# Group norm, eight-head attention with projection, then a second gamma-scaled attention layer

A Trainium2 kernel in raw Bass, and a series of changes to it. Each change is traced through the code, then its result is given.

Every engine runs the same plans in turn: a prologue, a first batch, a `Fori` loop of steady batches, a last batch and an epilogue. A plan is a list of slots whose entries, apart from those in `NO_BANK`, share three PSUM banks of `work`; the PE fills them in plan order and raises `s_w`, and the scalar or vector engine reads them and raises `s_wa` or `s_wd`. `QK` results are split by `HL` into `part_hi` and `part_lo`, and DMA copies stack those parts into `qs` and `ks`, counted by `s_stack`. Row maxima go through `mpart`, `mcol` and `mrow` into two extra rows of `qs`, which meet rows of ones in `ks`. Exponentials go to `probs`, products collect in `pv`, and the sums in `rec` normalise `attn` before the projection and the second layer.

## The inputs

The reference program's inputs, by name, type and shape:

~~~text
x: float32 [8, 256, 32, 32]
L0_conv_gn_w: float32 [256]
L0_conv_gn_b: float32 [256]
L0_conv_qkv_w: float32 [768, 256]
L0_conv_qkv_b: float32 [768]
L0_conv_proj_w: float32 [256, 256]
L0_conv_proj_b: float32 [256]
L1_conv_Wq: float32 [32, 256]
L1_conv_Wk: float32 [32, 256]
L1_conv_Wv: float32 [256, 256]
L1_conv_gamma: float32 [1]
~~~

## The kernel

This version passes the check below. Parts that the changes do not touch are left out, as marked.

~~~python
from contextlib import ExitStack
import concourse.bass as bass
from concourse import mybir
F32 = mybir.dt.float32
F32R = mybir.dt.float32r
I32 = mybir.dt.int32
ACT = mybir.ActivationFunctionType
ALU = mybir.AluOpType
AX = mybir.AxisListType
P = 128
B, C, T = 8, 256, 1024
KT = C // P
HEADS, CH = 8, 32
GROUPS = 2
GH = HEADS // GROUPS
HALF = T // 2
SB = T // P
QUARTER = T // 4
EPS = 1e-5
NEWTON = 3
SCALE = float(CH) ** -0.25
HI_HI_LO = 3 * CH
ROWS = HI_HI_LO + 2
L0_UNITS, L1_UNITS = 64, 8
SLOTS = L0_UNITS + L1_UNITS
STACK_DMAS = 6 * GH
PRING = 6
L1_AT = 48
PIECES, PIECES1 = 4, 2
PIECE = HALF // PIECES
def spread(plan, start, end, entries):
    for i, e in enumerate(entries):
        plan[start + i * (end - start) // len(entries)].append(e)
def max_entries(g, c):
    return [("M", g, c, j, tb, h) for j in range(GH) for tb in range(4) for h in range(2)] + [("MC", g, c), ("T", g, c)]
def plan_of(kind):
    plan = [[] for _ in range(SLOTS)]
    before, after = kind != "first", kind in ("first", "steady")
    chunk = {(g, c): max_entries(g, c) for g in range(GROUPS) for c in range(2)}
    maxima1 = [("M1", tb, h) for tb in range(SB) for h in range(2)] + [("MC1",), ("T1",)]
    qk = [[("QK", t, g, n) if n < 2 else ("HL", t, g) for t in range(2) for n in range(3)] for g in range(GROUPS)]
    early = 16
    def sums(g, c, at):
        plan[at].append(("SUM", g, c))
        for p in range(PIECES):
            plan[at + 1 + p].append(("R", g, c, p))
    def sums1():
        for c in range(4):
            at = L1_AT + 4 + 2 * c
            plan[at].append(("SUM1", c))
            for p in range(PIECES1):
                plan[at + 1 + p].append(("R1", c, p))
    if kind == "prologue":
        plan[0] = [("BN", 0), ("BN", 1), ("AGG",), ("G1",), ("G2",), ("NORM",), ("H", 0), ("H", 1)]
        plan[1] = qk[0]
        plan[2] = [e for e in qk[1] if e[0] == "QK"]
        plan[3] = chunk[0, 0] + [("HL", 0, 1), ("HL", 1, 1)]
        spread(plan, 4, 8, [("VT", 0, q) for q in range(2)] + [("PB",)])
        spread(plan, 4, 8, chunk[0, 1][:early])
        return plan
    if kind != "first":
        plan[0] += [("A", 3, 0), ("A", 3, 1)]
    if kind == "epilogue":
        plan[2] += [("P", m, 0) for m in range(KT)] + [("QK1", 0), ("VT1", 0), ("VT1", 1)]
        sums(1, 1, 3)
        plan[8] += [("P", m, 1) for m in range(KT)] + [("QK1", 1), ("VT1", 2), ("VT1", 3)] + maxima1
        sums1()
        return plan
    if before:
        sums(1, 1, 2)
        spread(plan, 7, 13, [("P", m, n) for n in range(2) for m in range(KT)] + [("QK1", n) for n in range(2)])
        spread(plan, 28, 29, [("VT1", 0)])
        spread(plan, 33, 47, [("VT1", q) for q in range(1, 4)])
    spread(plan, 3, 7, [("VT", 1, q) for q in range(2)])
    if after:
        for at, e in ((10, ("BN", 0)), (12, ("BN", 1)), (14, ("AGG",)), (15, ("G1",)), (16, ("G2",)), (17, ("NORM",)),
                      (19, ("H", 0)), (20, ("H", 1))):
            plan[at].append(e)
        spread(plan, 24, 36, [e for e in qk[0] if e[0] == "QK"])
        spread(plan, 34, 38, [("HL", t, 0) for t in range(2)])
        spread(plan, 58, 64, qk[1][:3])
        spread(plan, 64, 70, qk[1][3:])
        spread(plan, 42, 43, [("VT", 0, 0)])
        spread(plan, 57, 58, [("VT", 0, 1)])
    for ci, n in enumerate((14, 30, 46)):
        for pair in range(2):
            plan[n + 1 + pair].append(("A", ci, pair))
    sums(0, 0, 18)
    sums(0, 1, 35)
    sums(1, 0, 50)
    if before:
        sums1()
    spread(plan, 0, 9, chunk[0, 1][early:])
    spread(plan, 9, 27, chunk[1, 0])
    if before:
# ... lines 96 to 101 left out
NO_BANK = ("MC", "MC1", "BN", "AGG", "NORM", "H", "HL", "A", "R", "R1")
SCALAR_USES = ("QK", "VT", "VT1", "SUM", "SUM1")
def attention(nc, x, qkv_wT, qkv_b, gn_w, gn_b, proj_wT, proj_b, wqT, wkT, wvT, gamma, ident_in, gavg_in, out):
# ... lines 105 to 114 left out
    def w_base(kind, b, user="w"):
        n = size[user]
        if kind == "prologue":
            return 0
        if kind == "first":
            return n["prologue"]
        steady = n["prologue"] + n["first"] - n["steady"]
        if kind == "epilogue":
            return steady + n["steady"] * (B - 1) + n["last"]
        return n["steady"] * b + steady
    with ExitStack() as ctx:
        def sb(name, shape, dt=F32):
            return ctx.enter_context(nc.sbuf_tensor(name, shape, dt))
        def sem(name):
            return ctx.enter_context(nc.semaphore(name))
# ... lines 130 to 180 left out
        st = ctx.enter_context(nc.psum_tensor("st", [P, 2, T], F32))
        work = ctx.enter_context(nc.psum_tensor("work", [P, 3, HALF], F32))
        pv = ctx.enter_context(nc.psum_tensor("pv", [P, HALF], F32))
        s_norm_const = sem("s_norm_const")
        s_const = sem("s_const")
        s_ones = sem("s_ones")
        s_x = sem("s_x")
        s_y = sem("s_y")
        s_stats = sem("s_stats")
        s_rsqrt = sem("s_rsqrt")
        s_h = sem("s_h")
        s_w = sem("s_w")
        s_wd = sem("s_wd")
        s_wa = sem("s_wa")
        s_part = sem("s_part")
        s_scaled = sem("s_scaled")
        s_hi = sem("s_hi")
        s_hi1 = sem("s_hi1")
        s_stack = [sem(f"s_stack{g}") for g in range(GROUPS)]
        s_soft = sem("s_soft")
        s_stack1 = sem("s_l1_stack")
        s_mc = [[sem(f"s_mc{g}{c}") for c in range(2)] for g in range(GROUPS)]
        s_mhi = [[sem(f"s_mhi{g}{c}") for c in range(2)] for g in range(GROUPS)]
        s_mrow = [[sem(f"s_mrow{g}{c}") for c in range(2)] for g in range(GROUPS)]
        s_mc1 = sem("s_mc1")
        s_mhi1 = sem("s_mhi1")
        s_mrow1 = sem("s_mrow1")
        s_st0 = sem("s_st0")
        s_st1 = sem("s_st1")
        s_exp0 = sem("s_exp0")
        s_exp1 = sem("s_exp1")
        s_pv0 = sem("s_pv0")
# ... lines 213 to 226 left out
        L1_CHUNK = L1_AT // 16
        def wait_used(eng, e, kind, b):
            if e[0] in SCALAR_USES:
                eng.wait_ge(s_wa, w_base(kind, b, "a") + turn[kind][e])
            else:
                eng.wait_ge(s_wd, w_base(kind, b, "d") + turn[kind][e])
        def unit_use(n):
            if L1_AT <= n < L1_AT + L1_UNITS:
                return 1, n - L1_AT
            return 0, (n if n < L1_AT else n - L1_UNITS)
        def wait_unit_done(eng, sem0, sem1, n, b):
            layer, i = unit_use(n)
            if layer:
                eng.wait_ge(sem1, L1_UNITS * (b - 1) + i + 1)
            else:
                eng.wait_ge(sem0, L0_UNITS * b + i + 1)
        def wait_added(eng, i, b):
            ci, blk, pair = i // 16, i % 16 // 2, i % 2
            if blk == SB - 1:
                eng.wait_ge(s_addv, 8 * b + 2 * ci + pair + 1)
            else:
                eng.wait_ge(s_add0, ADDS0 * b + 12 * ci + 2 * (max(blk, 1) - 1) + pair + 1)
        def last_slot(ci):
            return 16 * ci + 15 + (L1_UNITS if ci >= L1_CHUNK else 0)
        def slots_of(kind):
            if kind == "prologue":
                return []
            if kind == "epilogue":
                return list(range(L1_AT, L1_AT + L1_UNITS))
            return [n for n in range(SLOTS) if kind != "first" or not L1_AT <= n < L1_AT + L1_UNITS]
        def stack_rows(eng, g, t, rows=(0, 1, 2), done=None):
            stack = (qs, ks)[t][g]
            hi, lo = part_hi[:, t, :].bitcast(F32), part_lo[:, t, :]
            for r in rows:
                src = ((hi, hi, lo) if t == 0 else (hi, lo, hi))[r]
                for j in range(GH):
                    eng.dma_start(stack[CH * r:CH * (r + 1), j, :].bitcast(F32),
                                  src[CH * j:CH * (j + 1), :]).then_inc(done or s_stack[g], 16)
        def run_steps(eng, step):
            step("prologue", -1)
            step("first", 0)
            with eng.Fori(1, B - 1) as b:
                step("steady", b)
            step("last", B - 1)
            step("epilogue", B)
        block = ctx.enter_context(nc.Block())
        @block.sync
        def _(sp):
            for k in range(KT):
                sp.dma_start(xa[:, k, :], x_v[0, :, k, :]).then_inc(s_x, 16)
            for dst, src in ((gavg[:, :], gavg_in), (gnw[:, :], gn_w), (gnb[:, :], gn_b), (qkvb[:, :], qkv_b)):
                sp.dma_start(dst, src).then_inc(s_norm_const, 16)
            for dst, src in ((wqkv[:, :, :], qkv_wT.rearrange("(k p) o -> p k o", p=P)),
                             (ident[:, :], ident_in),
                             (wproj[:, :, :], proj_wT.rearrange("(k p) o -> p k o", p=P)),
                             (wqk1[:, :, 0:CH], wqT.rearrange("(k p) o -> p k o", p=P)),
                             (wqk1[:, :, CH:2 * CH], wkT.rearrange("(k p) o -> p k o", p=P)),
                             (wv1[:, :, :], wvT.rearrange("(k p) o -> p k o", p=P)),
                             (projb[:, :], proj_b), (gam[:, :], gamma)):
                sp.dma_start(dst, src).then_inc(s_const, 16)
            for c in range(4):
                sp.sem_inc(s_out[c], 16)
            def max_rows(g, c, kind, b):
                wait_used(sp, ("T", g, c), kind, b)
                for part in range(2):
                    r = HI_HI_LO + part
                    for j in range(GH):
                        dst = qs[g][r:r + 1, j, c * HALF:(c + 1) * HALF].bitcast(F32).rearrange("o (t x) -> o t x", x=P)
                        sp.dma_start(dst, mrow[g][c][4 * j:4 * j + 4, part, :].bitcast(F32)).then_inc(s_mrow[g][c], 16)
            def step(kind, b):
                if kind == "prologue":
                    sp.wait_ge(s_hi, 1)
                    stack_rows(sp, 0, 0, (0,))
                    sp.wait_ge(s_part, 1)
                    stack_rows(sp, 0, 0, (2,))
                    sp.wait_ge(s_hi, 2)
                    stack_rows(sp, 0, 1, (0,))
                    sp.wait_ge(s_part, 2)
                    stack_rows(sp, 0, 1, (1,))
                    max_rows(0, 0, kind, b)
                    return
                if kind != "epilogue":
                    sp.wait_ge(s_wd, w_base(kind, b, "d"))
                    sp.wait_ge(s_part, 4 * b + 4)
                    for t in range(2):
                        stack_rows(sp, 1, t)
                if kind in ("first", "steady"):
                    sp.wait_ge(s_h, KT * (b + 1))
                    for k in range(KT):
                        sp.dma_start(xa[:, k, :], x_v[b + 1, :, k, :]).then_inc(s_x, 16)
                if kind == "first":
                    sp.dma_start(y[:, :, :], x_v[0]).then_inc(s_y, 16)
                if kind != "epilogue":
                    max_rows(0, 1, kind, b)
                if kind == "epilogue" or kind == "last" or kind == "steady":
                    wait_used(sp, ("QK1", 1), kind, b)
                    hi, lo = h[:, 0, :], h[:, 1, :]
                    for stack, p0, rows in ((qs1, 0, (hi, hi, lo)), (ks1, CH, (hi, lo, hi))):
                        for r, src in enumerate(rows):
                            sp.dma_start(stack[CH * r:CH * (r + 1), :].bitcast(F32), src[p0:p0 + CH, :]).then_inc(s_stack1, 16)
                if kind != "epilogue":
                    max_rows(1, 0, kind, b)
                if kind in ("first", "steady"):
                    sp.wait_ge(s_part, 4 * b + 6)
                    for t in range(2):
                        stack_rows(sp, 0, t)
                if kind != "first":
                    wait_used(sp, ("T1",), kind, b)
                    for part in range(2):
                        r = HI_HI_LO + part
                        dst = qs1[r:r + 1, :].bitcast(F32).rearrange("o (t x) -> o t x", x=P)
                        sp.dma_start(dst, mrow1[:, part, :].bitcast(F32)).then_inc(s_mrow1, 16)
                if kind != "epilogue":
                    max_rows(1, 1, kind, b)
                if kind != "first":
                    for c in range(4):
                        sp.wait_ge(s_done1, 4 * PIECES1 * (b - 1) + PIECES1 * (c + 1))
                        sp.dma_start(out_v[b - 1, :, :, c * QUARTER:(c + 1) * QUARTER],
                                     raw1[:, c, :, :]).then_inc(s_out[c], 16)
                if kind in ("steady", "last"):
                    sp.dma_start(y[:, :, :], x_v[b]).then_inc(s_y, 16)
                if kind in ("first", "steady"):
                    max_rows(0, 0, kind, b)
# ... lines 350 to 353 left out
        def _(pe):
# ... lines 355 to 383 left out
            def product_l0(n, b):
                _, i = unit_use(n)
                g, blk = i // 32, i % 16 // 2
                wait_unit_done(pe, s_exp0, s_exp1, n, b)
                for j in range(GH):
                    last = mm(pv[CH * j:CH * (j + 1), :], vt[:, blk, g * P + CH * j:g * P + CH * (j + 1)],
                              probs[:, (n - 1 + j // 2) % PRING, (j % 2) * HALF:(j % 2 + 1) * HALF],
                              start=(blk == 0), stop=(blk == SB - 1), tile_position=(0, CH * j))
                last.then_inc(s_pv0, 1)
            def pv_free(ci, kind, b):
                if ci == L1_CHUNK and kind != "first":
                    pe.wait_ge(s_copy1, 4 * b)
                elif ci > 0 or kind != "first":
                    pe.wait_ge(s_copy0, 4 * b + ci)
            def product_l1(n, kind, b, between):
                _, i = unit_use(n)
                wait_unit_done(pe, s_exp0, s_exp1, n, b)
                if i == 0:
                    pe.wait_ge(s_copy0, 4 * B if kind == "epilogue" else 4 * b + L1_CHUNK)
                elif i % 2 == 0:
                    pe.wait_ge(s_copy1, 4 * (b - 1) + i // 2)
# ... lines 405 to 414 left out
            def fill_bank(e, kind, b):
# ... lines 416 to 423 left out
                if what == "M":
                    _, g, c, j, tb, half = e
                    if (j, tb, half) == (0, 0, 0) and c == 0:
                        pe.wait_ge(s_stack[g], 16 * STACK_DMAS * (b + (2 if g == 0 else 1)))
                    t0 = c * HALF + tb * P
                    last = mm(bank, qs[g][0:HI_HI_LO, j, t0:t0 + P], ks[g][0:HI_HI_LO, j, half * HALF:(half + 1) * HALF],
# ... lines 430 to 436 left out
                elif what == "T":
                    _, g, c = e
                    pe.wait_ge(s_mc[g][c], b + (2 if (g, c) == (0, 0) else 1))
                    last = nc.tensor.transpose(bank[0:16, 0:P], mcol[:, :], ident[:, :])
                elif what == "T1":
# ... lines 442 to 486 left out
                elif what == "QK":
                    _, t, g, n = e
                    if (t, g, n) == (0, 0, 0):
                        pe.wait_ge(s_h, KT * (b + 2))
                        if kind == "prologue":
                            pe.wait_ge(s_const, 16 * 8)
                            pe.wait_ge(s_ones, 4)
                    col = t * C + g * P
                    for k in range(KT):
# ... lines 496 to 505 left out
            def step(kind, b):
                units = slots_of(kind)
                for n, entries in enumerate(plans[kind]):
                    entries = [e for e in entries if e[0] not in NO_BANK]
                    if n in units:
                        scores_by_key(n, kind, b)
                    if L1_AT + 2 <= n < L1_AT + 2 + L1_UNITS and n - 2 in units:
                        if n == L1_AT + 2:
                            wait_used(pe, ("VT1", 3), kind, b)
                        product_l1(n - 2, kind, b, entries)
                        continue
                    for e in entries:
                        fill_bank(e, kind, b)
                    if n == 1 and kind not in ("prologue", "first"):
                        product_l0(SLOTS - 1, b - 1)
                    elif n % 2 and n - 3 in units and unit_use(n - 2)[0] == 0:
                        ci = unit_use(n - 2)[1] // 16
                        if unit_use(n - 2)[1] % 16 == 1:
                            pv_free(ci, kind, b)
                            if ci == 2:
                                wait_used(pe, ("VT", 1, 1), kind, b)
                            elif ci == 0 and kind == "first":
                                wait_used(pe, ("VT", 0, 1), "prologue", b - 1)
                        product_l0(n - 2, b)
            run_steps(pe, step)
        @block.scalar
        def _(act):
            def exponentials(n, kind, b):
                layer, i = unit_use(n)
                if layer:
                    act.wait_ge(s_st1, L1_UNITS * (b - 1) + i + 1)
                else:
                    act.wait_ge(s_st0, L0_UNITS * b + i + 1)
                prev = n - PRING
                if kind == "first" and L1_AT <= prev < L1_AT + L1_UNITS:
                    prev -= -(-(prev - L1_AT + 1) // PRING) * PRING
                if kind == "epilogue" and n < L1_AT + PRING:
                    act.wait_ge(s_pv0, 32 * B)
                    act.wait_ge(s_addv, 8 * B)
                elif prev >= 0:
                    pl, pi = unit_use(prev)
                    if pl:
                        act.wait_ge(s_pv1, L1_UNITS * (b - 1) + pi + 1)
                        act.wait_ge(s_add1, ADDS1 * (b - 1) + 3 * (pi // 2) + 1)
                    else:
                        act.wait_ge(s_pv0, 32 * b + pi // 2 + 1)
                        wait_added(act, pi, b)
                elif kind != "first":
                    act.wait_ge(s_pv0, 32 * b + 1 + prev // 2)
                    wait_added(act, L0_UNITS + prev, b - 1)
                nc.scalar.activation(probs[:, n % PRING, :], st[:, n % 2, :], ACT.Exp).then_inc(s_exp1 if layer else s_exp0, 1)
            def use_bank(e, kind, b):
                i = place[kind][e]
                bank = work[:, i % 3, :]
                if e[0] == "QK" and e[3] == 0:
                    if kind == "prologue" and e == ("QK", 0, 0, 0):
                        act.wait_ge(s_scaled, 1)
                    if e[2] == 1 and kind == "prologue":
                        pass
                    elif e[1] == 0 and e[2] == 1:
                        act.wait_ge(s_stack[0], 16 * STACK_DMAS * (b + 2))
                    elif e[1] == 0 and kind != "prologue":
                        act.wait_ge(s_stack[1], 16 * STACK_DMAS * (b + 1))
                elif e == ("VT", 1, 0) and kind != "first":
                    act.wait_ge(s_pv0, 32 * b)
                elif e[0] == "SUM":
                    n = (4 * (b - 1) if e[1:] == (1, 1) else 4 * b) + 2 * e[1] + e[2]
                    if kind != "first" or e[1:] != (0, 0):
                        act.wait_ge(s_norm, PIECES * n)
                elif e[0] == "SUM1":
                    if e[1] >= 2:
                        act.wait_ge(s_done1, PIECES1 * (4 * (b - 1) + e[1] - 1))
                act.wait_ge(s_w, w_base(kind, b) + i + 1)
                if e[0] == "SUM":
                    last = nc.scalar.copy(rec[:, :], bank)
                elif e[0] == "SUM1":
                    last = nc.scalar.copy(rec1[:, e[1] % 2, :], bank[:, 0:QUARTER])
                elif e[0] == "QK":
                    _, t, g, n = e
                    dst = attn if kind == "prologue" and g == 1 else part_lo
                    last = nc.scalar.activation(dst[:, t, n * HALF:(n + 1) * HALF], bank, ACT.Identity,
                                                bias=qkbs[:, 2 * t + g:2 * t + g + 1], scale=SCALE)
                elif e[0] == "VT":
                    _, g, q = e
                    last = nc.scalar.copy(vt[:, 4 * q:4 * q + 4, g * P:(g + 1) * P], bank.rearrange("p (s c) -> p s c", s=4))
                else:
                    last = nc.scalar.copy(vt1[:, 2 * e[1]:2 * e[1] + 2, :], bank.rearrange("p (s c) -> p s c", s=2))
                last.then_inc(s_wa, 1)
            def step(kind, b):
                units = slots_of(kind)
                for n, entries in enumerate(plans[kind]):
                    if n in units:
                        exponentials(n, kind, b)
                    for e in entries:
                        if e[0] in SCALAR_USES:
                            use_bank(e, kind, b)
                        elif e[0] == "H":
                            act.wait_ge(s_stats, 6 * (b + 2))
                            if e[1] == 0 and kind != "prologue":
                                act.wait_ge(s_w, w_base(kind, b) + place[kind][("VT", 1, 1)] + 1)
                                if kind != "first":
                                    act.wait_ge(s_stack1, 96 * b)
                            nc.scalar.activation(h[:, e[1], :], xa[:, e[1], :], ACT.Identity, bias=aff_b[:, e[1]:e[1] + 1],
                                                 scale=aff_a[:, e[1]:e[1] + 1]).then_inc(s_h, 1)
                    if kind == "prologue":
                        continue
                    if L1_AT + 2 <= n < L1_AT + 2 + L1_UNITS and n % 2 and n - 2 in units:
                        c = (n - L1_AT - 3) // 2
                        act.wait_ge(s_pv1, L1_UNITS * (b - 1) + 2 * c + 2)
                        act.wait_ge(s_out[c], 16 * b)
                        nc.scalar.copy(raw1[:, c, :, :], pv[:, :].rearrange("p (m t) -> p m t", m=KT)).then_inc(s_copy1, 1)
                    ci = 3 if n == 1 and kind != "first" else {last_slot(c) + 2: c for c in range(3)}.get(n, -1)
                    if ci >= 0 and (kind != "epilogue" or ci == 3):
                        bb = b - 1 if ci == 3 else b
                        act.wait_ge(s_pv0, 32 * bb + 8 * (ci + 1))
                        if ci == 0 and kind != "first":
                            act.wait_ge(s_w, w_base(kind, b) + place[kind][("P", KT - 1, 1)] + 1)
                        nc.scalar.copy(attn[:, ci // 2, (ci % 2) * HALF:(ci % 2 + 1) * HALF], pv[:, :]).then_inc(s_copy0, 1)
            run_steps(act, step)
        @block.gpsimd
        def _(pool):
            pool.memset(ones[:, :], 1.0).then_inc(s_ones, 1)
            for i, rows in enumerate((ks[0][HI_HI_LO:ROWS, :, :], ks[1][HI_HI_LO:ROWS, :, :], ks1[HI_HI_LO:ROWS, :])):
                pool.wait_ge(s_ones, i + 1)
                pool.memset(rows.bitcast(F32), 1.0).then_inc(s_ones, 1)
            def step(kind, b):
                if kind == "prologue":
                    for t, r in ((0, 1), (1, 2)):
                        pool.wait_ge(s_hi, t + 1)
                        stack_rows(pool, 0, t, (r,), s_soft)
                    pool.wait_ge(s_soft, 16 * 2 * GH)
                    pool.sem_inc(s_stack[0], 16 * 2 * GH)
                    return
                base = w_base(kind, b)
                for n in slots_of(kind):
                    layer, i = unit_use(n)
                    if layer:
                        c = i // 2
                        if i % 2 == 0:
                            continue
                        pool.wait_ge(s_exp1, L1_UNITS * (b - 1) + i + 1)
                        if c:
                            pool.wait_ge(s_w, base + place[kind][("SUM1", c - 1)] + 1)
                        a0 = ADDS1 * (b - 1) + 3 * c
                        pool.tensor_tensor(acc1, probs[:, (n - 1) % PRING, :], probs[:, n % PRING, :],
                                           ALU.add).then_inc(s_add1, 1)
                        pool.wait_ge(s_add1, a0 + 1)
                        pool.tensor_tensor(acc1[:, 0:HALF], acc1[:, 0:HALF], acc1[:, HALF:T], ALU.add).then_inc(s_add1, 1)
                        pool.wait_ge(s_add1, a0 + 2)
                        pool.tensor_tensor(acc1[:, 0:QUARTER], acc1[:, 0:QUARTER], acc1[:, QUARTER:HALF],
                                           ALU.add).then_inc(s_add1, 1)
                        continue
                    ci, blk, pair = i // 16, i % 16 // 2, i % 2
                    if blk in (0, SB - 1):
                        continue
                    pool.wait_ge(s_exp0, L0_UNITS * b + i + 1)
                    if blk == 1 and pair == 0:
                        if ci == 0 and kind != "first":
                            pool.wait_ge(s_w, base)
                        elif ci == 1 and kind != "first":
                            pool.wait_ge(s_w, base + place[kind][("SUM", 1, 1)] + 1)
                        elif ci == 3 and kind != "first":
                            pool.wait_ge(s_w, base + place[kind][("SUM1", 3)] + 1)
                        elif ci >= 2:
                            pool.wait_ge(s_w, base + place[kind][("SUM", 0, ci - 2)] + 1)
                    a = acc[:, ci % 2, pair, :]
                    if blk > 1:
                        wait_added(pool, i - 2, b)
                    first = probs[:, (n - 2) % PRING, :] if blk == 1 else a
                    pool.tensor_tensor(a, first, probs[:, n % PRING, :], ALU.add).then_inc(s_add0, 1)
            run_steps(pool, step)
        @block.vector
        def _(dve):
            def use_bank(e, kind, b):
                base = w_base(kind, b)
                i = place[kind][e]
                if e[0] == "M" and e[3:] == (0, 0, 0):
                    g, c = e[1:3]
                    if g == c == 0 and kind != "prologue":
                        dve.wait_ge(s_mc[1][1], b + 1)
                    elif (g, c) == (0, 1):
                        dve.wait_ge(s_mc[0][0], b + 2)
                    elif g:
                        dve.wait_ge(s_mc[g - 1 + c][1 - c], b + 1)
                dve.wait_ge(s_w, base + i + 1)
                bank = work[:, i % 3, :]
                what = e[0]
                if what == "M":
                    _, g, c, j, tb, half = e
                    last = dve.reduce_max(mpart[:, 4 * j + tb, half:half + 1], bank, AX.X)
                elif what == "M1":
                    _, tb, half = e
                    last = dve.reduce_max(mpart1[:, tb, half:half + 1], bank, AX.X)
                elif what in ("T", "T1"):
                    if what == "T":
                        _, g, c = e
                        ahead = 1 if (g, c) == (0, 0) else 0
                        rows, src, done, hi_done, n = (mrow[g][c], bank[0:16, 0:P], s_mrow[g][c], s_mhi[g][c], b + ahead)
                        if kind not in ("prologue", "first") or (kind == "first" and ahead):
                            dve.wait_ge(done, 128 * n)
                    else:
                        rows, src, hi_done, n = mrow1, bank[0:SB, 0:P], s_mhi1, b - 1
                    dve.tensor_scalar(rows[:, 0, :], src, -1.0, None, ALU.mult).then_inc(hi_done, 1)
                    dve.wait_ge(hi_done, n + 1)
                    last = dve.scalar_tensor_tensor(rows[:, 1, :], src, -1.0, rows[:, 0, :].bitcast(F32),
                                                    ALU.mult, ALU.subtract)
                elif what == "P":
                    _, m, n = e
                    if (m, n) == (0, 0):
                        dve.wait_ge(s_y, 16 * b)
                    yy = y[:, m, n * HALF:(n + 1) * HALF]
                    last = dve.scalar_tensor_tensor(yy, bank, outb[:, m:m + 1], yy, ALU.add, ALU.add)
                elif what == "QK1":
                    n = e[1]
                    src = bank[0:2 * CH, :]
                    hi = h[0:2 * CH, 0, n * HALF:(n + 1) * HALF]
                    dve.tensor_copy(hi.bitcast(F32R), src).then_inc(s_hi1, 1)
                    dve.wait_ge(s_hi1, 2 * (b - 1) + n + 1)
                    last = dve.tensor_tensor(h[0:2 * CH, 1, n * HALF:(n + 1) * HALF].bitcast(F32R), src, hi, ALU.subtract)
                elif what == "PB":
                    dve.wait_ge(s_const, 16 * 8)
                    last = dve.tensor_tensor(outb[:, :], bank[:, 0:KT], projb[:, :], ALU.add)
                elif what == "G1":
                    n = 6 * (b + 1)
                    dve.tensor_copy(mu[:, :], bank[:, 0:KT])
                    dve.tensor_tensor(dev[:, :], mv[:, :, 0], bank[:, 0:KT], ALU.subtract).then_inc(s_stats, 1)
                    dve.wait_ge(s_stats, n + 2)
                    dve.tensor_tensor(dev2[:, :], dev[:, :], dev[:, :], ALU.mult).then_inc(s_stats, 1)
                    dve.wait_ge(s_stats, n + 3)
                    last = dve.tensor_tensor(vpd[:, :], dev2[:, :], mv[:, :, 1], ALU.add)
                elif what == "G2":
                    last = dve.tensor_scalar(var[:, :], bank[:, 0:KT], EPS, None, ALU.add)
                last.then_inc(s_wd, 1)
            def normalize(kind, b):
# ... lines 740 to 742 left out
                k = (2 + 3 * NEWTON) * (b + 1)
                dve.tensor_scalar(half[:, :], var[:, :].bitcast(I32), 1, None, ALU.logical_shift_right).then_inc(s_rsqrt, 1)
                dve.wait_ge(s_rsqrt, k + 1)
                dve.tensor_scalar(rstd[:, :].bitcast(I32), half[:, :], -1.0, float(0x5F3759DF), ALU.mult,
# ... lines 747 to 756 left out
                dve.wait_ge(s_stats, n + 4)
                dve.tensor_tensor(mua[:, :], mu[:, :], aff_a[:, :], ALU.mult).then_inc(s_stats, 1)
                dve.wait_ge(s_stats, n + 5)
                dve.tensor_tensor(aff_b[:, :], gnb[:, :], mua[:, :], ALU.subtract).then_inc(s_stats, 1)
                dve.wait_ge(s_stats, n + 6)
            def own_step(e, kind, b):
                if e[0] == "HL":
                    _, t, g = e
                    k = 4 * (b + 1) + 2 * g + t
                    wait_used(dve, ("QK", t, g, 1), kind, b)
                    if g == 0 and kind != "prologue":
                        dve.wait_ge(s_st0, L0_UNITS * b + 32)
                    src = part_lo
                    if kind == "prologue" and g == 1:
                        src = attn
                        dve.wait_ge(s_stack[0], 16 * STACK_DMAS)
                    dve.tensor_copy(part_hi[:, t, :], src[:, t, :]).then_inc(s_hi, 1)
                    dve.wait_ge(s_hi, k + 1)
                    dve.tensor_tensor(part_lo[:, t, :].bitcast(F32R), src[:, t, :], part_hi[:, t, :].bitcast(F32),
                                      ALU.subtract).then_inc(s_part, 1)
                elif e[0] == "R":
                    _, g, c, p = e
                    n = (4 * (b - 1) if (g, c) == (1, 1) else 4 * b) + 2 * g + c
                    if p == 0:
                        wait_used(dve, ("SUM", g, c), kind, b)
                        dve.wait_ge(s_copy0, n + 1)
                    r = rec[:, p * PIECE:(p + 1) * PIECE]
                    dve.reciprocal(r, r).then_inc(s_rec, 1)
                    dve.wait_ge(s_rec, PIECES * n + p + 1)
                    a = attn[:, g, c * HALF + p * PIECE:c * HALF + (p + 1) * PIECE]
                    dve.tensor_tensor(a, a, r, ALU.mult).then_inc(s_norm, 1)
                elif e[0] == "R1":
# ... lines 789 to 816 left out
                elif e[0] == "A":
                    _, ci, pair = e
                    bb = b - 1 if ci == 3 else b
                    i = 16 * ci + 14 + pair
                    dve.wait_ge(s_exp0, L0_UNITS * bb + i + 1)
# ... lines 822 to 825 left out
                elif e[0] == "MC":
                    _, g, c = e
                    wait_used(dve, ("M", g, c, GH - 1, 3, 1), kind, b)
                    dve.tensor_tensor(mcol[:, :], mpart[:, :, 0], mpart[:, :, 1], ALU.max).then_inc(s_mc[g][c], 1)
                else:
                    wait_used(dve, ("M1", SB - 1, 1), kind, b)
                    dve.tensor_tensor(mcol1[:, :], mpart1[:, :, 0], mpart1[:, :, 1], ALU.max).then_inc(s_mc1, 1)
            def step(kind, b):
                for entries in plans[kind]:
                    for e in entries:
                        if e[0] == "H":
                            continue
                        if e[0] in NO_BANK:
                            own_step(e, kind, b)
                        elif e[0] not in SCALAR_USES:
                            use_bank(e, kind, b)
            s_bn = sem("s_bn")
            dve.wait_ge(s_norm_const, 16 * 4)
            dve.tensor_scalar(qkbs[:, :], qkvb[:, 0:4], SCALE, None, ALU.mult).then_inc(s_scaled, 1)
            run_steps(dve, step)
def kernel(x, L0_conv_gn_w, L0_conv_gn_b, L0_conv_qkv_w, L0_conv_qkv_b, L0_conv_proj_w, L0_conv_proj_b,
           L1_conv_Wq, L1_conv_Wk, L1_conv_Wv, L1_conv_gamma):
    import numpy as np
    import concourse.bacc as bacc
    from concourse.bass_utils import run_bass_kernel_spmd
    def columns(v):
        return np.ascontiguousarray(np.asarray(v).reshape(-1, P).T)
    def parts_first(w):
        w = np.asarray(w)
        return np.swapaxes(w.reshape(HEADS, 3, CH, -1), 0, 1).reshape(3 * C, -1)
    x = np.asarray(x)
    group = np.arange(P) // (C // 32)
# ... lines 858 to 873 left out
    args = [nc.dram_tensor(f"in_{k}", a.shape, mybir.dt.from_np(a.dtype), kind="ExternalInput").ap()
            for k, a in arrays.items()]
    out = nc.dram_tensor("out_0", (B, C, T), F32, kind="ExternalOutput").ap()
# ... lines 877 to 880 left out
~~~

## The check

Each version is built for the chip and then run in the instruction-level simulator with its race detector on. The run must end, and the outputs must be finite and agree with the reference within bounds. A version can fail by a data race (a PSUM bank conflict among them), a semaphore race, a deadlock, NaN or inf, wrong values, a read of memory that it has not written, or a refusal by the build. The simulator fills memory that was never written with NaN and refuses most reads of bytes that still belong to an earlier tile.

## Change 1, to the kernel above

~~~diff
--- before.py
+++ after.py
@@ -53,10 +53,9 @@
     if kind == "prologue":
         plan[0] = [("BN", 0), ("BN", 1), ("AGG",), ("G1",), ("G2",), ("NORM",), ("H", 0), ("H", 1)]
         plan[1] = qk[0]
-        plan[2] = [e for e in qk[1] if e[0] == "QK"]
-        plan[3] = chunk[0, 0] + [("HL", 0, 1), ("HL", 1, 1)]
-        spread(plan, 4, 8, [("VT", 0, q) for q in range(2)] + [("PB",)])
-        spread(plan, 4, 8, chunk[0, 1][:early])
+        plan[2] = [e for e in qk[1] if e[0] == "QK"] + [("VT", 0, q) for q in range(2)] + [("PB",)]
+        plan[3] = chunk[0, 0]
+        plan[4] = [("HL", 0, 1), ("HL", 1, 1)] + chunk[0, 1][:early]
         return plan
     if kind != "first":
         plan[0] += [("A", 3, 0), ("A", 3, 1)]
@@ -299,10 +298,6 @@
                     stack_rows(sp, 0, 0, (0,))
                     sp.wait_ge(s_part, 1)
                     stack_rows(sp, 0, 0, (2,))
-                    sp.wait_ge(s_hi, 2)
-                    stack_rows(sp, 0, 1, (0,))
-                    sp.wait_ge(s_part, 2)
-                    stack_rows(sp, 0, 1, (1,))
                     max_rows(0, 0, kind, b)
                     return
                 if kind != "epilogue":
@@ -608,6 +603,11 @@
                             nc.scalar.activation(h[:, e[1], :], xa[:, e[1], :], ACT.Identity, bias=aff_b[:, e[1]:e[1] + 1],
                                                  scale=aff_a[:, e[1]:e[1] + 1]).then_inc(s_h, 1)
                     if kind == "prologue":
+                        if n == 1:
+                            act.wait_ge(s_hi, 2)
+                            stack_rows(act, 0, 1, (0,))
+                            act.wait_ge(s_part, 2)
+                            stack_rows(act, 0, 1, (1,))
                         continue
                     if L1_AT + 2 <= n < L1_AT + 2 + L1_UNITS and n % 2 and n - 2 in units:
                         c = (n - L1_AT - 3) // 2
~~~

The prologue plan puts `VT` and `PB` before the first maxima and `HL` of the second group after them, and two row blocks of `ks[0]` move from the sync queue to the scalar queue. Two things are to be checked: whether the prologue copies from all queues add exactly `16 * STACK_DMAS` to `s_stack[0]`, and whether the reordered users of `work` keep one bank order without a cycle of waits.

Each `stack_rows` row block is `GH` = 4 copies of 16. Sync issues rows 0 and 2 of `qs[0]`, which is 8 copies or 128. Scalar issues rows 0 and 1 of `ks[0]`, another 128. Gpsimd issues row 1 of `qs[0]` and row 2 of `ks[0]` on `s_soft`, waits for 128 there, and then adds 128 with `pool.sem_inc(s_stack[0], 16 * 2 * GH)`. The sum is 384, equal to `16 * STACK_DMAS`, and each of the six row blocks has one writer.

The PE, scalar and vector engines all walk `plans[kind]` slot by slot, and a reader waits for `base + i + 1` of the same `place`. The scalar engine stops after slot 1 for `s_part` at 2; that needs `("HL", 1, 0)`, which needs `("QK", 1, 0, 1)`, already copied in slot 1. The first maximum in slot 3 waits for 384, whose copies depend on nothing later than slot 1. `HL` in slot 4 waits for slot 2's `QK` and the same 384, and the next chunk's first maximum waits for `s_mc[0][0]` from slot 3. Every wait points backwards, so there is no cycle.

Verdict: it passes the check.

Result: the version passed the check.

## Change 2, on top of change 1

~~~diff
--- before.py
+++ after.py
@@ -555,9 +555,7 @@
                 if e[0] == "QK" and e[3] == 0:
                     if kind == "prologue" and e == ("QK", 0, 0, 0):
                         act.wait_ge(s_scaled, 1)
-                    if e[2] == 1 and kind == "prologue":
-                        pass
-                    elif e[1] == 0 and e[2] == 1:
+                    if e[1] == 0 and e[2] == 1:
                         act.wait_ge(s_stack[0], 16 * STACK_DMAS * (b + 2))
                     elif e[1] == 0 and kind != "prologue":
                         act.wait_ge(s_stack[1], 16 * STACK_DMAS * (b + 1))
@@ -577,8 +575,7 @@
                     last = nc.scalar.copy(rec1[:, e[1] % 2, :], bank[:, 0:QUARTER])
                 elif e[0] == "QK":
                     _, t, g, n = e
-                    dst = attn if kind == "prologue" and g == 1 else part_lo
-                    last = nc.scalar.activation(dst[:, t, n * HALF:(n + 1) * HALF], bank, ACT.Identity,
+                    last = nc.scalar.activation(part_lo[:, t, n * HALF:(n + 1) * HALF], bank, ACT.Identity,
                                                 bias=qkbs[:, 2 * t + g:2 * t + g + 1], scale=SCALE)
                 elif e[0] == "VT":
                     _, g, q = e
~~~

The prologue's `QK` of the second group now writes `part_lo` instead of `attn`, after a scalar-engine wait on `s_stack[0]`. Two things are to be checked: whether the wait on `s_stack[0]` can be met and covers every read of the first group's `part_lo`, and whether the prologue's `HL` of the second group reads the buffer that `QK` filled.

With `b` = -1 the wait is `16 * STACK_DMAS * (b + 2)` = 384. The scalar engine issued its 8 copies at the end of slot 1, sync issues 8, and gpsimd adds 128 after its own 8 have landed. All of them need nothing later than the two `HL` entries of slot 1, so the wait in slot 2 is met. The 24 copies include row 2 of `qs[0]` and row 1 of `ks[0]`, which are the reads of the first group's `part_lo`. This place holds.

The prologue's `HL` for group 1 still sets `src = attn`, then runs `dve.tensor_copy(part_hi[:, t, :], src[:, t, :])` in slot 4. The removed `dst = attn if kind == "prologue" and g == 1 else part_lo` was what filled `attn` there. The scalar copy into `attn` that raises `s_copy0` stands behind `if kind == "prologue":` and its `continue`, and the `R` multiply starts with `sums(0, 0, 18)` of the first batch. The vector engine therefore reads `attn` before its first write. The check refuses that read; a chip would split leftover bytes and lose the `QK` result.

Verdict: it reads memory that it has not written, or goes out of bounds.

Result: the version read memory that it had not written, or went out of bounds.

~~~text
RuntimeError: Attempt to read data for sbuf tensor attn (id: 35) accessed memory that's uninitialized
~~~

## Change 3, on top of change 1

~~~diff
--- before.py
+++ after.py
@@ -53,9 +53,11 @@
     if kind == "prologue":
         plan[0] = [("BN", 0), ("BN", 1), ("AGG",), ("G1",), ("G2",), ("NORM",), ("H", 0), ("H", 1)]
         plan[1] = qk[0]
-        plan[2] = [e for e in qk[1] if e[0] == "QK"] + [("VT", 0, q) for q in range(2)] + [("PB",)]
-        plan[3] = chunk[0, 0]
-        plan[4] = [("HL", 0, 1), ("HL", 1, 1)] + chunk[0, 1][:early]
+        plan[2] = [("VT", 0, q) for q in range(2)] + [("PB",)]
+        plan[3] = chunk[0, 0][:-1]
+        plan[4] = chunk[0, 1][:8]
+        plan[5] = chunk[0, 0][-1:] + qk[1]
+        plan[6] = chunk[0, 1][8:early]
         return plan
     if kind != "first":
         plan[0] += [("A", 3, 0), ("A", 3, 1)]
@@ -196,7 +198,6 @@
         s_hi = sem("s_hi")
         s_hi1 = sem("s_hi1")
         s_stack = [sem(f"s_stack{g}") for g in range(GROUPS)]
-        s_soft = sem("s_soft")
         s_stack1 = sem("s_l1_stack")
         s_mc = [[sem(f"s_mc{g}{c}") for c in range(2)] for g in range(GROUPS)]
         s_mhi = [[sem(f"s_mhi{g}{c}") for c in range(2)] for g in range(GROUPS)]
@@ -253,14 +254,13 @@
             if kind == "epilogue":
                 return list(range(L1_AT, L1_AT + L1_UNITS))
             return [n for n in range(SLOTS) if kind != "first" or not L1_AT <= n < L1_AT + L1_UNITS]
-        def stack_rows(eng, g, t, rows=(0, 1, 2), done=None):
+        def stack_rows(eng, g, t):
             stack = (qs, ks)[t][g]
             hi, lo = part_hi[:, t, :].bitcast(F32), part_lo[:, t, :]
-            for r in rows:
-                src = ((hi, hi, lo) if t == 0 else (hi, lo, hi))[r]
+            for r, src in enumerate((hi, hi, lo) if t == 0 else (hi, lo, hi)):
                 for j in range(GH):
                     eng.dma_start(stack[CH * r:CH * (r + 1), j, :].bitcast(F32),
-                                  src[CH * j:CH * (j + 1), :]).then_inc(done or s_stack[g], 16)
+                                  src[CH * j:CH * (j + 1), :]).then_inc(s_stack[g], 16)
         def run_steps(eng, step):
             step("prologue", -1)
             step("first", 0)
@@ -294,10 +294,8 @@
                         sp.dma_start(dst, mrow[g][c][4 * j:4 * j + 4, part, :].bitcast(F32)).then_inc(s_mrow[g][c], 16)
             def step(kind, b):
                 if kind == "prologue":
-                    sp.wait_ge(s_hi, 1)
-                    stack_rows(sp, 0, 0, (0,))
                     sp.wait_ge(s_part, 1)
-                    stack_rows(sp, 0, 0, (2,))
+                    stack_rows(sp, 0, 0)
                     max_rows(0, 0, kind, b)
                     return
                 if kind != "epilogue":
@@ -555,9 +553,7 @@
                 if e[0] == "QK" and e[3] == 0:
                     if kind == "prologue" and e == ("QK", 0, 0, 0):
                         act.wait_ge(s_scaled, 1)
-                    if e[2] == 1 and kind == "prologue":
-                        pass
-                    elif e[1] == 0 and e[2] == 1:
+                    if e[1] == 0 and e[2] == 1:
                         act.wait_ge(s_stack[0], 16 * STACK_DMAS * (b + 2))
                     elif e[1] == 0 and kind != "prologue":
                         act.wait_ge(s_stack[1], 16 * STACK_DMAS * (b + 1))
@@ -577,8 +573,7 @@
                     last = nc.scalar.copy(rec1[:, e[1] % 2, :], bank[:, 0:QUARTER])
                 elif e[0] == "QK":
                     _, t, g, n = e
-                    dst = attn if kind == "prologue" and g == 1 else part_lo
-                    last = nc.scalar.activation(dst[:, t, n * HALF:(n + 1) * HALF], bank, ACT.Identity,
+                    last = nc.scalar.activation(part_lo[:, t, n * HALF:(n + 1) * HALF], bank, ACT.Identity,
                                                 bias=qkbs[:, 2 * t + g:2 * t + g + 1], scale=SCALE)
                 elif e[0] == "VT":
                     _, g, q = e
@@ -604,10 +599,8 @@
                                                  scale=aff_a[:, e[1]:e[1] + 1]).then_inc(s_h, 1)
                     if kind == "prologue":
                         if n == 1:
-                            act.wait_ge(s_hi, 2)
-                            stack_rows(act, 0, 1, (0,))
                             act.wait_ge(s_part, 2)
-                            stack_rows(act, 0, 1, (1,))
+                            stack_rows(act, 0, 1)
                         continue
                     if L1_AT + 2 <= n < L1_AT + 2 + L1_UNITS and n % 2 and n - 2 in units:
                         c = (n - L1_AT - 3) // 2
@@ -630,11 +623,6 @@
                 pool.memset(rows.bitcast(F32), 1.0).then_inc(s_ones, 1)
             def step(kind, b):
                 if kind == "prologue":
-                    for t, r in ((0, 1), (1, 2)):
-                        pool.wait_ge(s_hi, t + 1)
-                        stack_rows(pool, 0, t, (r,), s_soft)
-                    pool.wait_ge(s_soft, 16 * 2 * GH)
-                    pool.sem_inc(s_stack[0], 16 * 2 * GH)
                     return
                 base = w_base(kind, b)
                 for n in slots_of(kind):
@@ -766,13 +754,9 @@
                     wait_used(dve, ("QK", t, g, 1), kind, b)
                     if g == 0 and kind != "prologue":
                         dve.wait_ge(s_st0, L0_UNITS * b + 32)
-                    src = part_lo
-                    if kind == "prologue" and g == 1:
-                        src = attn
-                        dve.wait_ge(s_stack[0], 16 * STACK_DMAS)
-                    dve.tensor_copy(part_hi[:, t, :], src[:, t, :]).then_inc(s_hi, 1)
+                    dve.tensor_copy(part_hi[:, t, :], part_lo[:, t, :]).then_inc(s_hi, 1)
                     dve.wait_ge(s_hi, k + 1)
-                    dve.tensor_tensor(part_lo[:, t, :].bitcast(F32R), src[:, t, :], part_hi[:, t, :].bitcast(F32),
+                    dve.tensor_tensor(part_lo[:, t, :].bitcast(F32R), part_lo[:, t, :], part_hi[:, t, :].bitcast(F32),
                                       ALU.subtract).then_inc(s_part, 1)
                 elif e[0] == "R":
                     _, g, c, p = e
~~~

The prologue delays the second group's `QK` and `HL` behind the first group's stacking, routes them through `part_lo`, and drops the gpsimd copies and `s_soft`. Two things are to be checked: whether `part_lo` and `part_hi` are overwritten only after all `STACK_DMAS` copies counted in `s_stack[0]` have landed, and whether `mcol` and `mpart` stay ordered with `T` placed after eight maxima of the next chunk.

Sync now issues 12 copies into `qs[0]` after `s_part` reaches 1, and scalar issues 12 into `ks[0]` after it reaches 2; 24 copies of 16 give 384. `HL` raises `s_part` only after `dve.wait_ge(s_hi, k + 1)`, so both parts are complete by then. In slot 5 `("QK", 0, 1, 0)` makes the scalar engine wait for 384 before it writes `part_lo`, and the later `QK` entries follow on that engine. `HL` of group 1 waits on `s_wa` for `("QK", t, 1, 1)`, so its writes to `part_hi` and `part_lo` also come after all 24 copies.

`MC` of chunk (0, 0) ends slot 3. The first maximum of chunk (0, 1) in slot 4 waits for `s_mc[0][0]` at `b + 2` = 1, so `mpart` is overwritten only after `MC` has read it. The PE's `T` waits for the same 1 before reading `mcol`. The vector engine waits on `s_w` for that `T` in slot 5, and its next `MC`, in the following plan, comes later in its program. `mcol` is therefore read before it is rewritten.

Verdict: it passes the check.

Result: the version passed the check.

## Change 4, on top of change 1

~~~diff
--- before.py
+++ after.py
@@ -604,10 +604,8 @@
                                                  scale=aff_a[:, e[1]:e[1] + 1]).then_inc(s_h, 1)
                     if kind == "prologue":
                         if n == 1:
-                            act.wait_ge(s_hi, 2)
-                            stack_rows(act, 0, 1, (0,))
                             act.wait_ge(s_part, 2)
-                            stack_rows(act, 0, 1, (1,))
+                            stack_rows(act, 0, 1)
                         continue
                     if L1_AT + 2 <= n < L1_AT + 2 + L1_UNITS and n % 2 and n - 2 in units:
                         c = (n - L1_AT - 3) // 2
~~~

In the prologue, the scalar engine drops its wait on `s_hi` and issues all three row blocks of `ks[0]` in one `stack_rows` call after `s_part` reaches 2. Two things are to be checked: whether the sync, scalar and gpsimd copies together add exactly `16 * STACK_DMAS` to `s_stack[0]`, and whether each row block of `ks[0]` has a single writer in the prologue.

Sync issues rows 0 and 2 of `qs[0]`, 8 copies or 128. Gpsimd issues 8 copies on `s_soft` and then adds 128. `stack_rows(act, 0, 1)` now takes the default rows `(0, 1, 2)`, so scalar issues 12 copies or 192. The sum is 448, against `16 * STACK_DMAS` = 384. Gpsimd's 128 and 16 of the other 20 copies already make 384, so the first maximum could start with four copies missing.

The gpsimd pairs are `((0, 1), (1, 2))`, and the second writes row 2 of `ks[0]` once `s_hi` reaches 2, counted on `s_soft`. The scalar engine writes the same rows 64 to 95 once `s_part` reaches 2. It waits nowhere on `s_soft`, and `s_part` tells only that the vector engine has finished `HL`. The two copies run from different queues, so either may land last: row 2 has two unordered writers, which is a data race. The collision exists when the scalar engine issues row 2, whereas the short count acts only when copies land and release a waiter, so the race is met first.

Verdict: it fails with a data race.

Result: the version failed with a data race.

~~~text
RaceCondition: Single-core race (core 0)
WRITE(ks0) without proper synchronization with prior op WRITE(ks0) that updates s_soft to 80, but this WRITE only waited on s_soft >= 0. Both are SDMA packets (numbered per (queue, engine) ring, over the whole run, in the order their producers registered them): prior is packets on SWDGE queue 0 (qPoolDynamic) engines 0,1,2,3,4,5,6,7,8,9,10,11,12,13,14,15 (#4 on engine 0); current is packets on HWDGE queue of Activation (qActDynamicHW) engines 0,1,2,3,4,5,6,7,8,9,10,11,12,13,14,15 (#8 on engine 0): different DMA queues, and nothing but a waited semaphore orders packets across queues. Remedy: wa [cut]
[cut]
~~~

## Change 5, on top of change 1

~~~diff
--- before.py
+++ after.py
@@ -766,13 +766,9 @@
                     wait_used(dve, ("QK", t, g, 1), kind, b)
                     if g == 0 and kind != "prologue":
                         dve.wait_ge(s_st0, L0_UNITS * b + 32)
-                    src = part_lo
-                    if kind == "prologue" and g == 1:
-                        src = attn
-                        dve.wait_ge(s_stack[0], 16 * STACK_DMAS)
-                    dve.tensor_copy(part_hi[:, t, :], src[:, t, :]).then_inc(s_hi, 1)
+                    dve.tensor_copy(part_hi[:, t, :], part_lo[:, t, :]).then_inc(s_hi, 1)
                     dve.wait_ge(s_hi, k + 1)
-                    dve.tensor_tensor(part_lo[:, t, :].bitcast(F32R), src[:, t, :], part_hi[:, t, :].bitcast(F32),
+                    dve.tensor_tensor(part_lo[:, t, :].bitcast(F32R), part_lo[:, t, :], part_hi[:, t, :].bitcast(F32),
                                       ALU.subtract).then_inc(s_part, 1)
                 elif e[0] == "R":
                     _, g, c, p = e
@@ -840,6 +836,8 @@
                         elif e[0] not in SCALAR_USES:
                             use_bank(e, kind, b)
             s_bn = sem("s_bn")
+            for rows in (ks[0][HI_HI_LO:ROWS, :, :], ks[1][HI_HI_LO:ROWS, :, :], ks1[HI_HI_LO:ROWS, :]):
+                dve.memset(rows.bitcast(F32), 1.0).then_inc(s_ones, 1)
             dve.wait_ge(s_norm_const, 16 * 4)
             dve.tensor_scalar(qkbs[:, :], qkvb[:, 0:4], SCALE, None, ALU.mult).then_inc(s_scaled, 1)
             run_steps(dve, step)
~~~

`HL` now always reads `part_lo`, without its prologue wait on `s_stack[0]`, and the vector engine gains memsets of the ones rows that increment `s_ones`. Two things are to be checked: whether `part_lo` holds the second group's `QK` result when the prologue's `HL` reads it, and whether `s_ones` at 4 implies that `ones` and every ones row are written, with no unordered writers.

The prologue's `QK` keeps `dst = attn if kind == "prologue" and g == 1 else part_lo`. In slot 4 `HL` of group 1 now reads `part_lo`, where `HL` of group 0 left the first group's low part. The second group's stacks would be split from the wrong data, so this place fails with wrong values.

Gpsimd still raises `s_ones` after `ones`, then for `i` = 0, 1, 2 waits for `i + 1` and writes one range of ones rows. The vector engine writes the same three row ranges and raises `s_ones` three times without a wait, so the total is 7. `pool.wait_ge(s_ones, i + 1)` with `i` = 0 can be met by gpsimd's own memset or by any of the vector engine's, which is a semaphore race. The PE's wait for 4 is equally open: three gpsimd memsets and the vector engine's first leave `ks1` unwritten. The two writers of each row range are unordered as well, but gpsimd meets its first wait before its first write to such a range. These lines precede `run_steps`, so they are met before the `HL` of slot 4. An early pass of that first wait alone would not make the two gpsimd memsets write the same bytes, because `ones` and `ks[0]` are different tensors.

Verdict: it fails with a semaphore race.

Result: the version failed with a semaphore race.

~~~text
SemaphoreRace: Pool (I-5388) waits for semaphore $102 s_ones >= 1, which can be met by Pool (I-5386) (incremented it to 1) and also by DVE (I-6139) (incremented it to 2), DVE (I-6140) (incremented it to 3), DVE (I-6141) (incremented it to 4): on hardware the wait may pass after either.
~~~

## Change 6, on top of change 1

~~~diff
--- before.py
+++ after.py
@@ -294,10 +294,8 @@
                         sp.dma_start(dst, mrow[g][c][4 * j:4 * j + 4, part, :].bitcast(F32)).then_inc(s_mrow[g][c], 16)
             def step(kind, b):
                 if kind == "prologue":
-                    sp.wait_ge(s_hi, 1)
-                    stack_rows(sp, 0, 0, (0,))
                     sp.wait_ge(s_part, 1)
-                    stack_rows(sp, 0, 0, (2,))
+                    stack_rows(sp, 0, 0)
                     max_rows(0, 0, kind, b)
                     return
                 if kind != "epilogue":
~~~

In the prologue, the sync engine drops its wait on `s_hi` and issues all three row blocks of `qs[0]` in one `stack_rows` call after `s_part` reaches 1. Two things are to be checked: whether each row block of `qs[0]` has a single writer in the prologue, and whether `s_stack[0]` reaches `16 * STACK_DMAS` only when all rows of `qs[0]` and `ks[0]` have landed.

The gpsimd pairs are `((0, 1), (1, 2))`, and the first writes row 1 of `qs[0]`, rows 32 to 63, once `s_hi` reaches 1, counted on `s_soft`. `stack_rows(sp, 0, 0)` takes the default rows `(0, 1, 2)`, so sync writes rows 32 to 63 as well, once `s_part` reaches 1. Dropping the `s_hi` wait is harmless by itself, because `HL` raises `s_part` only after `dve.wait_ge(s_hi, k + 1)`. But sync waits nowhere on `s_soft`. By the Trainium skill, page "DMA: Bandwidth & Descriptors", the ordering a kernel author has between two copies is the completion semaphore, and none of sync's waits here leads back to that of gpsimd's copy. Row 1 has two unordered writers, which is a data race on `qs[0]`.

Sync now adds 12 copies or 192, scalar 8 or 128, and gpsimd 128, which makes 448 against `16 * STACK_DMAS` = 384. Gpsimd's 128 and 16 of the other 20 copies reach 384, so a waiter could pass with four copies missing. That second fault acts only once copies land, while the two writers of row 1 collide as soon as sync issues its copy, so the race is met first.

Verdict: it fails with a data race.

Result: the version failed with a data race.

~~~text
RaceCondition: Single-core race (core 0)
WRITE(qs0) without proper synchronization with prior op WRITE(qs0) that updates s_soft to 16, but this WRITE only waited on s_soft >= 0. Both are SDMA packets (numbered per (queue, engine) ring, over the whole run, in the order their producers registered them): prior is packets on SWDGE queue 0 (qPoolDynamic) engines 0,1,2,3,4,5,6,7,8,9,10,11,12,13,14,15 (#0 on engine 0); current is packets on HWDGE queue of SP (qSPDynamicHW) engines 0,1,2,3,4,5,6,7,8,9,10,11,12,13,14,15 (#18 on engine 0): different DMA queues, and nothing but a waited semaphore orders packets across queues. Remedy: wait the e [cut]
[cut]
~~~
